# A change to a kernel

A Trainium2 kernel in raw Bass. Each change is traced through the code before it is run; then its result is given, and at the end why.

## The inputs

From the reference program:

~~~python
kernel_name = 'mk_early_fusion_d1_tok_img512_r4_da41ed'
~~~

The reference program's inputs, by name, type and shape:

~~~text
x: float32 [128, 3, 176, 208]
txt: float32 [128, 32, 128]
L0_tok_W: float32 [128, 768]
L0_tok_b: float32 [128]
L0_tok_cls_token: float32 [1, 1, 128]
L0_tok_pos_emb: float32 [1, 144, 1]
L0_attn_We1: float32 [128, 256]
L0_attn_be1: float32 [256]
L0_attn_We2: float32 [256, 128]
L0_attn_be2: float32 [128]
L0_attn_Wk1: float32 [128, 256]
L0_attn_bk1: float32 [256]
L0_attn_Wk2: float32 [256, 128]
L0_attn_bk2: float32 [128]
L0_ffn_Wr: float32 [128, 8]
L0_ffn_W1: float32 [8, 128, 512]
L0_ffn_b1: float32 [8, 512]
L0_ffn_W2: float32 [8, 512, 128]
L0_ffn_b2: float32 [8, 128]
~~~

## The kernel

This version passes the check below. Parts that the changes do not touch are left out, as marked.

~~~python
import concourse.bass as bass
from concourse import mybir
from contextlib import ExitStack
import numpy as np
IMGS = 128
PATCHES = 143
TXT = 32
TOK = 1 + PATCHES + TXT
HALF = TOK // 2
D = 128
PK = 6
PAIRS = IMGS // 2
SIDE = 112
REST = TOK - SIDE
STARTS = (0, TOK + REST, SIDE)
WIDE = STARTS[1] + 128
HTW = 416
XD = D + 8
JUNK = -1e30
HID = 256
DA = 64
E = 8
F = 512
FT = F // 128
CAP = 1024
CH = CAP // 128
COLS = 2 * IMGS
BLK = COLS // 128
EPS = 1e-5
GRP = 128 // E
FOLDS = 4
GN = HALF * COLS // GRP
LATE = 8
EARLY = PAIRS - LATE
PARTS = (2 * SIDE * EARLY // GRP, 2 * REST * EARLY // GRP, 2 * SIDE * LATE // GRP, 2 * REST * LATE // GRP)
HI_BITS = 14
LO_BITS = 16
HI_STEPS = HI_BITS // 2
STEPS = (HI_BITS + LO_BITS) // 2
LOOK = 5
HE = E // 2
RING = 3
TW = HALF + 2
def fusion_program(nc, x, txt, tok_w, tok_b, cls, pos, w_up, b_up, w_e2, w_e2t, b_e2, b_e2t, w_kq, b_kq,
# ... lines 45 to 47 left out
    ALU = mybir.AluOpType
    ACT = mybir.ActivationFunctionType
    AX = mybir.AxisListType
    out_pairs = out.rearrange("(t m) n d -> t m n d", m=2)
    rows_dram = out.rearrange("i n d -> (i n) d")
    xm_dram = nc.dram_tensor("xm_dram", (IMGS * TOK, D), mybir.dt.float32, kind="Internal").ap()
    xm_pairs = xm_dram.rearrange("(t m n) d -> t m n d", m=2, n=TOK)
    ab_dram = [nc.dram_tensor(name, (E, SIDE, 2, n), mybir.dt.float32, kind="Internal").ap()
               for name, n in (("ab_early", EARLY), ("ab_late", LATE))]
    rest_dram = [nc.dram_tensor(name, (E, 2 * REST, n), mybir.dt.float32, kind="Internal").ap()
                 for name, n in (("rest_early", EARLY), ("rest_late", LATE))]
    ctx = ExitStack()
    with ctx:
        def sb(name, shape, dt=f32):
            return ctx.enter_context(nc.sbuf_tensor(name, shape, dt))
        def sem(name):
            return ctx.enter_context(nc.semaphore(name))
        ident_s = sb("ident_s", [128, 128])
# ... lines 66 to 84 left out
        bup_s = sb("bup_s", [128, 4])
        we2_s = sb("we2_s", [128, 2, XD])
        be2_s = sb("be2_s", [128, XD])
        we2t_s = sb("we2t_s", [D, 2, 128])
        be2t_s = sb("be2t_s", [D, 128])
        turn_w = sb("turn_w", [128, XD])
        wkq_s = sb("wkq_s", [128, 2, 128])
        bkq_s = sb("bkq_s", [128, 1])
        wr_s = sb("wr_s", [D, E])
        sizes = (PK * D, PK * D, PK * 2 * PATCHES, PK * 2 * PATCHES, 4 * TOK, 4 * TOK)
# ... lines 95 to 102 left out
        w1_s = sb("w1_s", [D, E, F])
        b1_s = sb("b1_s", [128, E, FT])
        w2_s = sb("w2_s", [128, E, FT, D])
        b2_s = sb("b2_s", [128, E, D])
        xs = sb("xs", [128, 2, PK, 2 * PATCHES])
        xs_hi, xs_lo = [p.rearrange("p (k n) -> p k n", k=PK) for p in part[2:4]]
        shared = sb("shared", [128, 2 * FT * 512])
        hid = shared[:, 0:4 * WIDE].rearrange("p (m n) -> p m n", m=4)
        hT = shared[:, 4 * WIDE:4 * WIDE + 2 * HTW].rearrange("p (k n) -> p k n", k=2)
        at = 4 * WIDE + 2 * HTW
        h0 = shared[:, at:at + 6 * XD].rearrange("p (k c d) -> p k c d", k=2, c=3)
        at += 6 * XD
        prob = shared[:, at:at + 3 * TOK].rearrange("p (c k) -> p c k", c=3)
        st1 = sb("st1", [128, 3, 6])
        mv1 = sb("mv1", [128, 3, 2])
        rs1 = sb("rs1", [128, 2, 3])
        xn = sb("xn", [128, 3, D])
        xnT_hi = sb("xnT_hi", [D, 2 * TOK], f32r)
        xnT_lo = sb("xnT_lo", [D, 2 * TOK], f32r)
        hid_hi, hid_lo = [p.rearrange("p (m n) -> p m n", m=2) for p in part[4:6]]
        kT = sb("kT", [DA, 2 * TOK])
        qT = sb("qT", [DA, WIDE])
        emb = sb("emb", [128, 3, XD])
        nmax = sb("nmax", [128, 3])
        rsum = sb("rsum", [128, 3])
        rinv = sb("rinv", [128, 3])
        side_T = sb("side_T", [SIDE, 3, 128])
        rest_T = sb("rest_T", [128, 3, 128])
        h1 = sb("h1", [128, 2, 3, XD])
        st2 = sb("st2", [128, 3, 6])
        mv2 = sb("mv2", [128, 3, 2])
        rs2 = sb("rs2", [128, 2, 3])
        shift = sb("shift", [128, 2, 3])
        minus_s = sb("minus_s", [128, 3])
# ... lines 137 to 179 left out
        first = sb("first", [128, BLK, E])
# ... lines 181 to 187 left out
        CT = CH * 128
# ... lines 189 to 196 left out
        B = [ctx.enter_context(nc.psum_tensor(f"bank{n}", [128, 512], f32)) for n in range(8)]
# ... lines 198 to 223 left out
        s_kq = sem("kq_done")
        s_k = sem("kT_ready")
        s_q = sem("qT_ready")
        s_em = sem("emb_done")
        s_emb = sem("emb_ready")
        s_sc = sem("scores_done")
# ... lines 230 to 308 left out
        NW = 14
        NL = 10
        def slot16(t, par):
            return 8 * (t - par) + 16
        def slot96(t, par):
            return 48 * (t - par) + 96
        def wait(eng, s, value):
            if not isinstance(value, int) or value > 0:
                eng.wait_ge(s, value)
        def steps(eng, step):
            for t in range(-3, 2):
                step(t, t % 2)
            with eng.Fori(2, PAIRS - 7, 2) as i:
                step(i, 0)
                step(i + 1, 1)
            for t in range(PAIRS - 6, PAIRS + 1):
                step(t, t % 2)
        def there(t):
            return not isinstance(t, int) or 0 <= t < PAIRS
        def product(pe, to, w_hi, w_lo, x_hi, x_lo, start, stop):
            pe.matmul(to, w_lo, x_hi, start=start, stop=False)
            pe.matmul(to, w_hi, x_hi, start=False, stop=False)
            return pe.matmul(to, w_hi, x_lo, start=False, stop=stop)
        def looked_up(e):
            return B[6:8] if e < LOOK else B[0:2]
        def table_bank(k):
            return B[5 - k % 2][:, 0:2 * BLK * (HALF + 1)].rearrange("p (e b n) -> p e b n", e=2, b=BLK)
        def chunk(rows, c):
            return rows[:, STARTS[c]:STARTS[c] + 128]
        UP = [B[2], B[3], B[4], B[6]]
        REST_AT = (0, 2, 1)
        block = ctx.enter_context(nc.Block())
        @block.sync
        def _(sp):
            def load_x(t, par):
                wait(sp, s_xl, 2 * t - 2)
                sp.dma_start(xs[:, par], x[t]).then_inc(s_x[par], 16)
            def load_txt(t, par):
                wait(sp, s_t0, t - 1)
                sp.dma_start(hT[:, par, 1 + PATCHES:1 + PATCHES + 2 * TXT], txt[t]).then_inc(s_txt[par], 16)
            def store_rows(to, rows, done):
                for m, at, n, c, token in ((0, 0, SIDE, 0, 0), (1, 0, SIDE - 1, 1, 1), (1, SIDE - 1, 1, 1, 0),
                                           (0, 0, REST, 2, SIDE), (1, REST, TXT, 2, 1 + PATCHES),
                                           (1, REST + TXT, REST - TXT, 2, SIDE)):
                    sp.dma_start(to[m, token:token + n], rows[at:at + n, c, 0:D]).then_inc(done, 16)
            def store(t, par):
                wait(sp, s_h1, t + 1)
                store_rows(out_pairs[t], h1[:, par], s_out[par])
            def store_xm(t, par):
                wait(sp, s_xm, t + 1)
                store_rows(xm_pairs[t], xm[:, par], s_xs[par])
# ... lines 360 to 363 left out
            for dst, src in ((tokb_s[:], tok_b), (cls_s[:], cls), (wr_s[:], wr), (turn_w[:, 0:D], ident),
                             (pos_s[:], pos), (ident_s[:], ident), (wup_s[:], w_up), (bup_s[:], b_up),
                             (we2_s[:, :, 0:D], w_e2), (we2t_s[:], w_e2t), (be2_s[:, 0:D], b_e2),
                             (be2t_s[:], b_e2t), (wkq_s[:], w_kq), (bkq_s[:], b_kq)):
# ... lines 368 to 372 left out
            def to_scratch(part, pairs):
                for m in range(2):
                    sp.dma_start(ab_dram[part][:, :, m].rearrange("e p t -> p e t"), lg[0:SIDE, :, m, pairs]
                                 ).then_inc(b_ls, 16)
                sp.dma_start(rest_dram[part].rearrange("e p t -> p e t"), lg[:, :, 2, pairs]
                             ).then_inc(b_ls, 16)
            def by_group(part):
                sp.wait_ge(b_ls, 48 * (part + 1))
                a, b, c = sum(PARTS[0:2 * part]), sum(PARTS[0:2 * part + 1]), sum(PARTS[0:2 * part + 2])
                sp.dma_start(lgs[:, a:b], ab_dram[part].rearrange("e p c t -> e (p c t)").rearrange(
                    "e (k n) -> (e k) n", k=GRP)).then_inc(b_ll, 16)
                sp.dma_start(lgs[:, b:c], rest_dram[part].rearrange("e p t -> e (p t)").rearrange(
                    "e (k n) -> (e k) n", k=GRP)).then_inc(b_ll, 16)
            def by_row(part, first, n):
                ab, rest = ab_dram[part], rest_dram[part]
                low = SIDE - HALF
                for k, m, to, rows in ((0, 0, 0, ab[:, 0:HALF, 0]), (0, 1, 0, ab[:, SIDE - 1:SIDE, 1]),
                                       (0, 1, 1, ab[:, 0:HALF - 1, 1]), (1, 0, 0, ab[:, HALF:SIDE, 0]),
                                       (1, 1, 0, ab[:, HALF - 1:SIDE - 1, 1]), (1, 0, low, rest[:, 0:REST]),
                                       (1, 1, low, rest[:, REST + TXT:2 * REST]),
                                       (1, 1, HALF - TXT, rest[:, REST:REST + TXT])):
                    at = (2 * k + m) * PAIRS + first
                    sp.dma_start(lg_rows[to:to + rows.shape[1], :, at:at + n], rows.rearrange("e p t -> p e t")
                                 ).then_inc(b_lr, 16)
            def step(t, par):
                if there(t + 5):
                    load_x(t + 5, 1 - par)
                if there(t + 4):
                    load_txt(t + 4, par)
                if there(t - 1):
                    store_xm(t - 1, 1 - par)
                if there(t):
                    store(t, par)
                if isinstance(t, int) and t == PAIRS - 4:
                    sp.wait_ge(s_lg, EARLY)
                    to_scratch(0, slice(0, EARLY))
                if isinstance(t, int) and t == PAIRS - 3:
                    by_group(0)
# ... lines 411 to 417 left out
        def _(pe):
            pe.wait_ge(s_wl, 1)
            def project(t, par, half):
                pe.wait_ge(s_xl, 2 * t + 1 + half)
                if half == 0:
                    wait(pe, s_h0, t - 1)
                for k in range(3 * half, 3 * half + 3):
                    last = product(pe, B[par][:, 0:2 * PATCHES], tokw_hi[:, k, :], tokw_lo[:, k, :],
                                   xs_hi[:, k, :], xs_lo[:, k, :], k == 0, k == PK - 1)
                last.then_inc(s_pj[half], 1)
            def centre_router():
                pe.wait_ge(s_w, 16 * NW)
                pe.wait_ge(s_const, 1)
                pe.matmul(B[5][:, 0:E], ones_s[:], wr_s[:], start=True, stop=True).then_inc(s_cs, 1)
                pe.wait_ge(s_wc, 1)
                for m in range(2):
                    pe.matmul(B[7][:, m * E:(m + 1) * E], we2t_s[:, m, :], turn_w[:, D:XD], start=True, stop=True)
                pe.matmul(B[7][:, 2 * E:3 * E], be2t_s[:], turn_w[:, D:XD], start=True, stop=True
                          ).then_inc(s_ew, 1)
            def turn_h(t, par):
                pe.wait_ge(s_hT, t + 1)
                if isinstance(t, int) and t == 0:
                    centre_router()
                    pe.wait_ge(s_wl, 2)
                    pe.wait_ge(s_ht0, 1)
                for c in range(3):
                    last = pe.matmul(B[par][:, c * XD:(c + 1) * XD], chunk(hT[:, par], c), turn_w[:],
                                     start=True, stop=True)
                last.then_inc(s_t0, 1)
            def turn_xn(t):
                pe.wait_ge(s_xn, t + 1)
                for c, rows in ((0, SIDE), (1, SIDE), (2, 128)):
                    last = pe.transpose(B[6][:, STARTS[c]:STARTS[c] + rows], xn[0:rows, c, :],
                                        ident_s[0:rows, 0:rows])
                last.then_inc(s_t1, 1)
            def up(t):
                pe.wait_ge(s_xnl, t + 1)
                for m in range(4):
                    product(pe, UP[m][:, 0:2 * TOK], wup_hi[:, m, :], wup_lo[:, m, :], xnT_hi[:],
                            xnT_lo[:], True, True).then_inc(s_up, 1)
            def keys(t):
                for m in range(2):
                    pe.wait_ge(s_rl[m], t + 1)
                    last = product(pe, B[2][:, 0:2 * TOK], wkq_hi[:, m, :], wkq_lo[:, m, :],
                                   hid_hi[:, m, :], hid_lo[:, m, :], m == 0, m == 1)
                last.then_inc(s_kq, 1)
            def embed(t):
                pe.wait_ge(s_ra, 4 * t + 4)
                wait(pe, s_h1, t)
                if isinstance(t, int) and t == 0:
                    pe.wait_ge(s_ex, 1)
                for c in range(3):
                    for m in range(2):
                        last = pe.matmul(B[7][:, c * XD:(c + 1) * XD],
                                         chunk(hid[:, 2 + m, :], c),
                                         we2_s[:, m, :], start=(m == 0), stop=(m == 1))
                last.then_inc(s_em, 1)
            def scores(t):
                pe.wait_ge(s_k, t + 1)
                pe.wait_ge(s_q, t + 1)
                for m in range(2):
                    last = pe.matmul(B[4][:, m * TOK:(m + 1) * TOK], chunk(qT, m),
                                     kT[:, m * TOK:(m + 1) * TOK], start=True, stop=True)
                last.then_inc(s_sc, 1)
                for m, at, key, n in ((0, 0, 0, TOK), (1, 0, STARTS[1], SIDE), (1, SIDE, TOK, REST)):
                    first = SIDE + m * REST
                    last = pe.matmul(B[5][m * REST:(m + 1) * REST, at:at + n], qT[:, first:first + REST],
                                     kT[:, key:key + n], start=True, stop=True)
                last.then_inc(s_sc, 1)
            def turn_prob(t):
                flat = prob[:].rearrange("p c k -> p (c k)")
                for c in range(3):
                    pe.wait_ge(s_exp, 3 * t + 1 + c)
                    at = c * TOK + (REST if c == 1 else 0)
                    pe.transpose(B[2][0:SIDE, c * 128:(c + 1) * 128], flat[:, at:at + SIDE], ident_s[:])
                    if c == 1:
                        pe.transpose(B[3][:, REST:REST + 128], flat[:, SIDE:SIDE + 2 * REST], ident_s[:])
                for m, to in ((0, 128 + REST), (1, 0)):
                    last = pe.matmul(B[3][m * REST:(m + 1) * REST, to:to + REST], prob[:, 2, SIDE:TOK],
                                     ident_s[:, m * REST:(m + 1) * REST], start=True, stop=True)
                last.then_inc(s_ta, 1)
            def attend(t):
                pe.wait_ge(s_emb, t + 1)
                pe.wait_ge(s_pa, t + 1)
                pe.wait_ge(s_pd, t + 1)
                for m in range(2):
                    to = B[7][:, m * XD:(m + 1) * XD]
                    pe.matmul(to, side_T[:, m, :], emb[0:SIDE, m, :], start=True, stop=False)
                    pe.matmul(to, rest_T[:, REST_AT[m], :], emb[:, 2, :], start=False, stop=True)
                for m in range(2):
                    pe.matmul(B[7][m * REST:(m + 1) * REST, 2 * XD:3 * XD], side_T[:, 2, m * REST:(m + 1) * REST],
                              emb[0:SIDE, m, :], start=True, stop=False)
                pe.matmul(B[7][:, 2 * XD:3 * XD], rest_T[:, REST_AT[2], :], emb[:, 2, :], start=False,
                          stop=True).then_inc(s_o, 1)
            def step(t, par):
                if there(t):
                    keys(t)
                    embed(t)
                    scores(t)
                if there(t + 3):
                    project(t + 3, 1 - par, 0)
                if there(t + 2):
                    turn_h(t + 2, par)
                if there(t):
                    turn_prob(t)
                if there(t + 1):
                    turn_xn(t + 1)
                if there(t):
                    attend(t)
                if there(t + 1):
                    up(t + 1)
                if there(t + 3):
                    project(t + 3, 1 - par, 1)
            steps(pe, step)
            pe.wait_ge(s_const, 2)
            def turn_spread(n):
                pe.wait_ge(b_sp, n)
                pe.transpose(B[n % 2][:, 0:128], spread[:], ident_s[:]).then_inc(b_sT, 1)
            turn_spread(1)
            turn_spread(2)
            pe.matmul(B[3][:, 2:3], group_s[:], rows_s[:], start=True, stop=False)
            with pe.Fori(1, STEPS + 1) as i:
                pe.wait_ge(b_mk, i)
# ... lines 541 to 556 left out
            def prefixes(g):
                if g:
                    pe.wait_ge(b_ch, 2)
                for w, ready in enumerate((b_eq, b_gt)):
                    for e in range(g * HE, (g + 1) * HE):
                        pe.wait_ge(ready, e + 1)
                        for b in range(BLK):
                            at = (e % 2 * BLK + b) * HALF
                            last = pe.matmul(B[2 * w + e % HE // 2][:, at:at + HALF],
                                             gteq[:, w, e, b * 128:(b + 1) * 128], upto_b[:], start=True, stop=True)
                        if e % 2:
                            last.then_inc(b_px, 1)
            def ranks_before_columns(g):
                pe.wait_ge(b_to, 4 * g + 4)
                if g:
                    pe.wait_ge(b_ta, 2)
                to = B[4][:, 0:4 * HE].rearrange("p (w e b) -> p w e b", w=2, e=HE)
                pe.matmul(to[:, :, :, 0], before_b[:], totals[:, g, :, :, 0], start=True, stop=True)
                pe.matmul(to[:, :, :, 1], before_b[:], totals[:, g, :, :, 1], start=True, stop=False)
                pe.matmul(to[:, :, :, 1], ones_b[:], totals[:, g, :, :, 0], start=False, stop=True)
                for b in range(BLK):
                    last = pe.matmul(B[4][:, 4 * HE:5 * HE], ones_b[:], totals[:, g, 1, :, b],
                                     start=(b == 0), stop=(b == BLK - 1))
                last.then_inc(b_pf, 1)
            def prefix_changes(k):
                pe.wait_ge(b_ch, k + 1)
                if k >= 2:
                    pe.wait_ge(b_ta, k - 1)
                of, to = chosen[:, k % 2], table_bank(k)
                pe.matmul(to[:, :, 0, 0:HALF], change_b, of[:, :, 0, :], start=True, stop=True)
                pe.matmul(to[:, :, 1, 0:HALF], change_b, of[:, :, 1, :], start=True, stop=False)
                pe.matmul(to[:, :, 1, 0:HALF], wrap_b, of[:, :, 0, :], start=False, stop=True)
                pe.matmul(to[:, :, 0, HALF], last_b, of[:, :, 0, HALF - 1], start=True, stop=True)
                pe.matmul(to[:, :, 1, HALF], last_b, of[:, :, 1, HALF - 1], start=True, stop=False)
                pe.matmul(to[:, :, 1, HALF], first_b, of[:, :, 0, HALF - 1], start=False, stop=True
                          ).then_inc(b_df, 1)
# ... lines 593 to 631 left out
            def val_logits(e):
                pe.wait_ge(c_gT, 2 * e + 2)
                for c in range(CH):
                    last = pe.matmul(B[0][:, c:c + 1], gT[:, e % 2, c, :], wr_s[:, e:e + 1],
                                     start=True, stop=True)
                last.then_inc(c_v, 1)
            def expert_up(n):
                e, q = n // 2, n % 2
                pe.wait_ge(c_gp, e + 1)
                for f in range(FT):
                    k = n * FT + f
                    cols = slice(f * 128, (f + 1) * 128)
                    if k >= 4:
                        pe.wait_ge(c_ge, k - 3)
                    product(pe, B[2 + k % 4][:, :], w1_hi[:, e % 2, cols], w1_lo[:, e % 2, cols],
                            gT_hi[:, e % 2, 4 * q:4 * q + 4, :], gT_lo[:, e % 2, 4 * q:4 * q + 4, :],
                            True, True).then_inc(c_up, 1)
# ... lines 649 to 677 left out
        def _(act):
            def round_x(t, par, half):
                act.wait_ge(s_x[par], slot16(t, par))
                wait(act, s_pj[half], t)
                part = slice(3 * half, 3 * half + 3)
                act.copy(xs_hi[:, part, :], xs[:, par, part, :]).then_inc(s_xh, 1)
            def keep_hT(t, par):
                act.wait_ge(s_pj[1], t + 1)
                act.wait_ge(s_txt[par], slot16(t, par))
                wait(act, s_t0, t - 1)
                to = hT[:, par, 1:1 + 2 * (TOK + TXT - 1)].rearrange("p (m n) -> p m n", m=2)
                act.activation(to[:, :, 0:PATCHES],
                               B[par][:, 0:2 * PATCHES].rearrange("p (m n) -> p m n", m=2),
                               ACT.Identity, bias=tokb_s[:]).then_inc(s_hT, 1)
            def relus(t):
                for m in range(4):
                    act.wait_ge(s_up, 4 * t + 1 + m)
                    wait(act, s_rl[m] if m < 2 else s_em, t)
                    act.activation(hid[:, m, 0:2 * TOK], UP[m][:, 0:2 * TOK], ACT.Relu,
                                   bias=bup_s[:, m:m + 1]).then_inc(s_ra, 1)
                    if m < 2:
                        act.wait_ge(s_ra, 4 * t + 1 + m)
                        wait(act, s_kq, t)
                        act.copy(hid_hi[:, m, :], hid[:, m, 0:2 * TOK]).then_inc(s_rh, 1)
            def keep_k(t):
                act.wait_ge(s_kq, t + 1)
                wait(act, s_sc, 2 * t)
                act.activation(kT[:], B[2][0:DA, 0:2 * TOK], ACT.Identity,
                               bias=bkq_s[0:DA, :]).then_inc(s_k, 1)
            def normalise_h1(t, par):
                act.wait_ge(s_sh, t + 1)
                wait(act, s_xs[par], slot96(t - 2, par))
                for c in range(3):
                    last = act.activation(xm[:, par, c, :], h1[:, par, c, 0:D], ACT.Identity,
                                          bias=shift[:, 1, c:c + 1], scale=rs2[:, 1, c:c + 1])
                last.then_inc(s_xm, 1)
            def exps(t):
                wait(act, s_ta, t)
                wait(act, s_ri, t)
                for c in range(3):
                    if c != 1:
                        act.wait_ge(s_nm, 2 * t + 1 + c // 2)
                    scored = B[4][:, c * TOK:(c + 1) * TOK] if c < 2 else B[5][:, 0:TOK]
                    act.activation(prob[:, c, :], scored, ACT.Exp, bias=nmax[:, c:c + 1],
                                   accum_out=rsum[:, c:c + 1]).then_inc(s_exp, 1)
            def keep_side_T(t):
                act.wait_ge(s_ta, t + 1)
                wait(act, s_o, t)
                act.copy(side_T[:], B[2][0:SIDE, 0:384].rearrange("p (c q) -> p c q", c=3)).then_inc(s_pa, 1)
            def keep_xnT(t):
                act.wait_ge(s_t1, t + 1)
                wait(act, s_up, 4 * t)
                act.copy(xnT_hi[:], B[6][:, 0:2 * TOK]).then_inc(s_xnT, 1)
            def step(t, par):
                if there(t + 2):
                    keep_hT(t + 2, par)
                if there(t):
                    keep_k(t)
                if there(t - 1):
                    normalise_h1(t - 1, 1 - par)
                if there(t + 3):
                    round_x(t + 3, 1 - par, 1)
                if there(t):
                    exps(t)
                    keep_side_T(t)
                if there(t + 1):
                    keep_xnT(t + 1)
                if there(t + 4):
                    round_x(t + 4, par, 0)
                if there(t + 1):
                    relus(t + 1)
# ... lines 749 to 756 left out
            act.wait_ge(b_ll, 64)
            act.activation(prs[:], lgs[:], ACT.Exp, bias=ngown[:]).then_inc(b_ps, 1)
            def count(numbers, i):
                act.activation(reach[:, 2, :], numbers, ACT.Sign, bias=cand[:, 2:3], scale=-1.0,
                               accum_out=cnt[:, 2:3]).then_inc(b_cs, 1)
                act.wait_ge(b_fo, i)
                act.activation(folded[:], B[4][:, 0:GN // FOLDS], ACT.Identity,
                               accum_out=cnt[:, 1:2]).then_inc(b_cf, 1)
# ... lines 765 to 783 left out
            def keep_totals(g):
                for n in range(4):
                    act.wait_ge(b_px, 4 * g + n + 1)
                    act.copy(totals[:, g, n // 2, n % 2 * 2:n % 2 * 2 + 2, :],
                             B[n][:, 0:2 * BLK * HALF].rearrange("p (e b n) -> p e b n", e=2, b=BLK)[:, :, :, HALF - 1]
                             ).then_inc(b_to, 1)
            def keep_table(k):
                act.wait_ge(b_df, k + 1)
                act.copy(table[:, 2 * k:2 * k + 2, :, 0:HALF + 1], table_bank(k)).then_inc(b_ta, 1)
# ... lines 793 to 798 left out
            def keep_gT(e):
                if e >= 2:
                    act.wait_ge(c_gp, e - 1)
                    act.wait_ge(c_v, e - 1)
                for q in range(2):
                    act.wait_ge(c_t, 2 * e + q + 1)
                    act.copy(gT[:, e % 2, 4 * q:4 * q + 4, :], B[q][:].rearrange("p (c n) -> p c n", c=4)
                             ).then_inc(c_gT, 1)
                act.wait_ge(c_v, e + 1)
                act.activation(vexp[:, e, :], B[0][:, 0:CH], ACT.Exp, bias=ngmax[:, e:e + 1]
                               ).then_inc(c_ve, 1)
            act.wait_ge(s_w2, 16 * NL)
            keep_gT(0)
            for n in range(2 * E):
                if n >= 2:
                    act.wait_ge(c_dn, n - 1)
                for f in range(FT):
                    k = n * FT + f
                    act.wait_ge(c_up, k + 1)
                    act.activation(act1[:, n % 2, f, :], B[2 + k % 4][:, :], ACT.Gelu,
                                   bias=b1_s[:, n // 2, f:f + 1]).then_inc(c_ge, 1)
                if n % 2 == 0 and n // 2 + 1 < E:
                    keep_gT(n // 2 + 1)
        @block.vector
        def _(dve):
            dve.memset(ones_s[:], 1.0)
            dve.memset(ones_b[:], 1.0)
            dve.memset(half_s[:], -0.5)
            dve.memset(eps_s[:], EPS)
            dve.memset(rest_T[:], 0.0)
            dve.memset(hid[:, 2:4, 2 * TOK:WIDE], 0.0)
            dve.memset(hT[:, :, 2 * TOK:WIDE], 0.0)
            dve.memset(qT[:, 2 * TOK:WIDE], 0.0)
            dve.memset(minus_s[:], -1.0).then_inc(s_const, 1)
            dve.wait_ge(s_wt, 16)
            dve.tensor_copy(tokw_hi[:], tokw_s[:]).then_inc(s_wh, 1)
            dve.wait_ge(s_wh, 1)
            dve.tensor_tensor(tokw_lo[:], tokw_s[:], tokw_hi[:].bitcast(f32), ALU.subtract).then_inc(s_wl, 1)
            dve.wait_ge(s_w, 16 * NW)
            split = ((wup_s, wup_hi, wup_lo), (wkq_s, wkq_hi, wkq_lo))
            for w, w_hi, w_lo in split:
                last = dve.tensor_copy(w_hi[:], w[:])
            last.then_inc(s_wh, 1)
            dve.wait_ge(s_wh, 2)
            for w, w_hi, w_lo in split:
                last = dve.tensor_tensor(w_lo[:], w[:], w_hi[:].bitcast(f32), ALU.subtract)
            last.then_inc(s_wl, 1)
            dve.wait_ge(s_cs, 1)
            dve.scalar_tensor_tensor(out=turn_w[:, D:XD], in0=B[5][:, 0:E], scalar=-1.0 / D, in1=wr_s[:],
                                     op0=ALU.mult, op1=ALU.add).then_inc(s_wc, 1)
            dve.wait_ge(s_ew, 1)
            dve.tensor_copy(we2_s[:, :, D:XD], B[7][:, 0:2 * E].rearrange("p (m e) -> p m e", m=2))
            dve.tensor_copy(be2_s[:, D:XD], B[7][:, 2 * E:3 * E]).then_inc(s_ex, 1)
            dve.wait_ge(s_ex, 1)
            def split_hid1(t):
                dve.wait_ge(s_rh, 2 * t + 2)
                dve.tensor_tensor(hid_lo[:, 1, :], hid[:, 1, 0:2 * TOK], hid_hi[:, 1, :].bitcast(f32),
                                  ALU.subtract).then_inc(s_rl[1], 1)
            def split_xnT(t):
                dve.wait_ge(s_xnT, t + 1)
                dve.tensor_tensor(xnT_lo[:], B[6][:, 0:2 * TOK], xnT_hi[:].bitcast(f32),
                                  ALU.subtract).then_inc(s_xnl, 1)
            def keep_q(t):
                dve.wait_ge(s_kq, t + 1)
                wait(dve, s_sc, 2 * t)
                dve.tensor_scalar(qT[:, 0:2 * TOK], B[2][DA:2 * DA, 0:2 * TOK], bkq_s[DA:2 * DA, :], None,
                                  ALU.add).then_inc(s_q, 1)
            def keep_emb(t):
                dve.wait_ge(s_em, t + 1)
                wait(dve, s_o, t)
                dve.tensor_tensor(emb[:], B[7][:, 0:3 * XD].rearrange("p (c d) -> p c d", c=3),
                                  be2_s[:].unsqueeze(1).to_broadcast([128, 3, XD]),
                                  ALU.add).then_inc(s_emb, 1)
            def maxima(t):
                wait(dve, s_exp, 3 * t)
                dve.wait_ge(s_sc, 2 * t + 1)
                dve.tensor_reduce(nmax[:, 0:2], B[4][:, 0:2 * TOK].rearrange("p (c k) -> p c k", c=2),
                                  AX.X, ALU.max, negate=True).then_inc(s_nm, 1)
                dve.wait_ge(s_sc, 2 * t + 2)
                dve.tensor_reduce(nmax[:, 2:3], B[5][:, 0:TOK], AX.X, ALU.max, negate=True).then_inc(s_nm, 1)
            def stats(rows, st, s_st):
                for c in range(3):
                    last = dve.bn_stats(st[:, c, :], rows[:, c, 0:D])
                last.then_inc(s_st, 1)
            def mean_variance(t, st, mv, s_st, used, s_mv):
                dve.wait_ge(s_const, 1)
                if used is not None:
                    wait(dve, used, t)
                dve.wait_ge(s_st, t + 1)
                for c in range(3):
                    last = dve.bn_aggr(mv[:, c, :], st[:, c, :])
                last.then_inc(s_mv, 1)
            def turned(par):
                return B[par][:, 0:3 * XD].rearrange("p (c d) -> p c d", c=3)
            def stats_h0(t, par):
                wait(dve, s_xn, t)
                dve.wait_ge(s_t0, t + 1)
                stats(turned(par), st1, s_st1)
            def normalise_h0(t, par):
                wait(dve, s_t1, t)
                dve.wait_ge(s_r1[1], t + 1)
                for c in range(3):
                    last = dve.tensor_scalar(xn[:, c, :], turned(par)[:, c, 0:D], mv1[:, c, 0:1],
                                             rs1[:, 1, c:c + 1], ALU.subtract, ALU.mult)
                last.then_inc(s_xn, 1)
            def keep_h0(t, par):
                dve.wait_ge(s_t0, t + 1)
                wait(dve, s_h1, t - 1)
                dve.tensor_tensor(h0[:, par], turned(par), pos_s[:], ALU.add).then_inc(s_h0, 1)
            def keep_rest_T(t):
                dve.wait_ge(s_ta, t + 1)
                wait(dve, s_o, t)
                flat = rest_T[:].rearrange("p c q -> p (c q)")
                dve.tensor_copy(flat[0:REST, 0:192], B[3][0:REST, REST:REST + 192])
                dve.tensor_copy(flat[REST:128, 192:384], B[3][REST:128, 0:192]).then_inc(s_pd, 1)
                dve.reciprocal(rinv[:], rsum[:]).then_inc(s_ri, 1)
            def residual(t, par):
                dve.wait_ge(s_ri, t + 1)
                wait(dve, s_out[par], slot96(t - 2, par))
                wait(dve, s_xm, t - 1)
                wait(dve, s_lg, t - 1)
                dve.wait_ge(s_o, t + 1)
                for c in range(3):
                    last = dve.scalar_tensor_tensor(out=h1[:, par, c, :], in0=B[7][:, c * XD:(c + 1) * XD],
                                                    scalar=rinv[:, c:c + 1], in1=h0[:, par, c, :],
                                                    op0=ALU.mult, op1=ALU.add)
                last.then_inc(s_h1, 1)
                dve.wait_ge(s_h1, t + 1)
                stats(h1[:, par], st2, s_st2)
                mean_variance(t, st2, mv2, s_st2, s_sh, s_mv2)
            def step(t, par):
                if there(t):
                    keep_q(t)
                    maxima(t)
                if there(t):
                    keep_emb(t)
                if there(t + 2):
                    stats_h0(t + 2, par)
                if there(t):
                    keep_rest_T(t)
                if there(t + 2):
                    mean_variance(t + 2, st1, mv1, s_st1, None, s_mv1)
                if there(t + 1):
                    split_xnT(t + 1)
                if there(t):
                    residual(t, par)
                if there(t + 1):
                    split_hid1(t + 1)
                if there(t + 2):
                    normalise_h0(t + 2, par)
                    keep_h0(t + 2, par)
                if isinstance(t, int) and t == PAIRS - 3:
                    dve.wait_ge(s_lg, EARLY)
                    dve.tensor_reduce(pmax[:, 0], lg[:, :, :, 0:EARLY], AX.XY, ALU.max)
# ... lines 953 to 962 left out
            dve.memset(rows_s[:], GN / 2)
            dve.tensor_scalar(ngroup_s[:], group_s[:], -0.5, None, ALU.mult).then_inc(s_const, 1)
            dve.wait_ge(s_const, 2)
            dve.wait_ge(s_lg, PAIRS)
# ... lines 967 to 978 left out
            def start_search(bits):
                step = 1 << (bits - 2)
                dve.memset(bit[:], float(step))
                for k in range(3):
                    dve.memset(lift[:, k:k + 1], (k + 1) * step / 4)
                    dve.memset(base[:, k:k + 1], (k + 1) * step / 4 - (k == 2) / 2)
                    last = dve.memset(cand[:, k:k + 1], (k + 1) * step - (k == 2) / 2)
                last.then_inc(b_in, 1)
            def count(numbers):
                dve.tensor_scalar(reach[:, 1, :], numbers, cand[:, 1:2], None, ALU.is_ge).then_inc(b_mk, 1)
                dve.tensor_scalar(reach[:, 0, :], numbers, cand[:, 0:1], None, ALU.is_ge, ALU.add,
                                  accum_out=cnt[:, 0:1]).then_inc(b_ct, 1)
            def search(numbers, t, first, last):
                def step(i, ends):
                    dve.wait_ge(b_tt, i)
                    dve.tensor_scalar(met[:], B[3][:, 0:3], float(CAP), None, ALU.is_ge, ALU.add,
                                      accum_out=gain[:]).then_inc(b_kb, 1)
                    dve.wait_ge(b_kb, i)
                    dve.scalar_tensor_tensor(out=cand[:], in0=gain[:].to_broadcast([128, 3]), scalar=bit[:],
                                             in1=base[:], op0=ALU.mult, op1=ALU.add).then_inc(b_ca, 1)
                    dve.scalar_tensor_tensor(out=t, in0=gain[:], scalar=bit[:], in1=t, op0=ALU.mult,
                                             op1=ALU.add).then_inc(b_tu, 1)
                    dve.wait_ge(b_ca, i)
                    if not ends:
                        count(numbers)
                    dve.wait_ge(b_tu, i)
                    dve.tensor_scalar(bit[:], bit[:], 0.25, None, ALU.mult)
                    dve.tensor_scalar(lift[:], lift[:], 0.25, None, ALU.mult).then_inc(b_nx, 1)
                    dve.wait_ge(b_nx, i)
                    dve.scalar_tensor_tensor(out=base[:], in0=lift[:], scalar=t, in1=low[:], op0=ALU.add,
                                             op1=ALU.add).then_inc(b_ba, 1)
                    dve.wait_ge(b_ba, i)
                count(numbers)
# ... lines 1012 to 1043 left out
            def compare(g):
                for to, op, ready in ((eq, ALU.is_equal, b_eq), (gt, ALU.is_gt, b_gt)):
                    for e in range(g * HE, (g + 1) * HE):
                        dve.tensor_scalar(to[:, e, :], prb[:, e, :], limit[:, e:e + 1], None, op).then_inc(ready, 1)
            def first_ranks(g):
                dve.wait_ge(b_pf, g + 1)
# ... lines 1050 to 1075 left out
            def columns_begun(e):
                if e >= 2:
                    dve.wait_ge(b_lo, e - 1)
                for b in range(BLK):
                    last = dve.tensor_scalar(begun[:, e % 2, b, :], rank_u[:], first[:, b, e:e + 1], None,
                                             ALU.is_ge)
                last.then_inc(b_be, 1)
# ... lines 1083 to 1118 left out
            def split_inputs(e):
                if e >= 2:
                    dve.wait_ge(c_up, 2 * FT * (e - 1))
                dve.tensor_copy(w1_hi[:, e % 2, :], w1_s[:, e, :])
                dve.wait_ge(c_gT, 2 * e + 2)
                dve.tensor_copy(gT_hi[:, e % 2], gT[:, e % 2]).then_inc(c_hr, 1)
                dve.wait_ge(c_hr, e + 1)
                dve.tensor_tensor(w1_lo[:, e % 2, :], w1_s[:, e, :], w1_hi[:, e % 2, :].bitcast(f32), ALU.subtract)
                dve.tensor_tensor(gT_lo[:, e % 2], gT[:, e % 2], gT_hi[:, e % 2].bitcast(f32),
                                  ALU.subtract).then_inc(c_gp, 1)
            def values(e):
                dve.wait_ge(c_ve, e + 1)
                dve.tensor_scalar(val[:, e, :], vexp[:, e, :], pinv[:, e:e + 1], None, ALU.mult
                                  ).then_inc(c_va, 1)
            def weigh(n):
# ... lines 1134 to 1137 left out
                dve.tensor_tensor(y[:, n % 4], B[6 + n % 2][:].rearrange("p (c d) -> p c d", c=4),
                                  b2_s[:, e, :].unsqueeze(1).to_broadcast([128, 4, D]),
                                  ALU.add).then_inc(c_yb, 1)
                dve.wait_ge(c_yb, n + 1)
                dve.wait_ge(c_va, e + 1)
# ... lines 1143 to 1159 left out
        def _(pool):
            pool.wait_ge(s_const, 1)
            def split_x(t, par, half):
                pool.wait_ge(s_xh, 2 * t + 1 + half)
                part = slice(3 * half, 3 * half + 3)
                pool.tensor_tensor(xs_lo[:, part, :], xs[:, par, part, :], xs_hi[:, part, :].bitcast(f32),
                                   ALU.subtract).then_inc(s_xl, 1)
            def split_hid0(t):
                pool.wait_ge(s_rh, 2 * t + 1)
                pool.tensor_tensor(hid_lo[:, 0, :], hid[:, 0, 0:2 * TOK], hid_hi[:, 0, :].bitcast(f32),
                                   ALU.subtract).then_inc(s_rl[0], 1)
            def rstd(t, mv, rs, s_r):
                pool.tensor_tensor(rs[:, 0, :], mv[:, :, 1], eps_s[:, 0:3], ALU.add).then_inc(s_r[0], 1)
                pool.wait_ge(s_r[0], t + 1)
                pool.tensor_tensor(rs[:, 1, :], rs[:, 0, :], half_s[:, 0:3], ALU.pow).then_inc(s_r[1], 1)
            def shifts(t):
                pool.tensor_tensor(shift[:, 0, :], mv2[:, :, 0], minus_s[:], ALU.mult).then_inc(s_mm, 1)
                pool.wait_ge(s_mm, t + 1)
                pool.wait_ge(s_r2[1], t + 1)
                pool.tensor_tensor(shift[:, 1, :], shift[:, 0, :], rs2[:, 1, :], ALU.mult).then_inc(s_sh, 1)
            def keep_logits(t, par):
                pool.wait_ge(s_r2[1], t + 1)
                at = bass.ds(t, 1) if not isinstance(t, int) else slice(t, t + 1)
                pool.tensor_tensor(lg[:, :, :, at].rearrange("p e c t -> p c (e t)"), h1[:, par, :, D:XD],
                                   rs2[:, 1, :].unsqueeze(2).to_broadcast([128, 3, E]), ALU.mult
                                   ).then_inc(s_lg, 1)
            def step(t, par):
                if there(t + 3):
                    split_x(t + 3, 1 - par, 1)
                if there(t + 4):
                    split_x(t + 4, par, 0)
                if there(t + 2):
                    pool.wait_ge(s_mv1, t + 3)
                    wait(pool, s_xn, t + 2)
                    rstd(t + 2, mv1, rs1, s_r1)
                if there(t + 1):
                    split_hid0(t + 1)
                if there(t):
                    pool.wait_ge(s_mv2, t + 1)
                    wait(pool, s_xm, t)
                    rstd(t, mv2, rs2, s_r2)
                    shifts(t)
                    keep_logits(t, par)
            split_x(0, 0, 0)
            steps(pool, step)
            for par in range(2):
                pool.wait_ge(s_xs[par], 96 * (PAIRS // 2))
                pool.wait_ge(s_out[par], 96 * (PAIRS // 2))
            def gather(e):
                pool.wait_ge(b_ro, e + 1)
                if e >= RING:
                    pool.wait_ge(c_t, 2 * (e - RING) + 2)
                for c in range(CH):
                    pool.indirect_dma_start(out=g[:, e % RING, c, :], out_offset=None, in_=xm_dram,
                                            in_offset=bass.IndirectOffsetOnAxis(ap=row[:, e, c:c + 1], axis=0)
                                            ).then_inc(c_g[e % RING], 16)
            def add_rows(n):
                e, q = n // 2, n % 2
                pool.wait_ge(c_y, n + 1)
                if q == 0 and e >= 1:
                    pool.wait_ge(c_sc[(e - 1) % 2], 16 * CH * ((e - 1) // 2 + 1))
                for c in range(4):
                    pool.indirect_dma_start(out=rows_dram, in_=y[:, n % 4, c, :], in_offset=None,
                                            out_offset=bass.IndirectOffsetOnAxis(
                                                ap=row[:, e, 4 * q + c:4 * q + c + 1], axis=0),
                                            compute_op=ALU.add).then_inc(c_sc[e % 2], 16)
            for e in range(RING):
                gather(e)
# ... lines 1228 to 1234 left out
def kernel(x, txt, L0_tok_W, L0_tok_b, L0_tok_cls_token, L0_tok_pos_emb, L0_attn_We1, L0_attn_be1,
# ... lines 1236 to 1240 left out
    def a(v):
        return np.asarray(v)
    def tiles(v, n):
        return v.reshape((n, 128) + v.shape[1:]).swapaxes(0, 1)
    p = a(x).reshape(PAIRS, 2, 3, 11, 16, 13, 16).transpose(0, 4, 6, 2, 1, 3, 5)
    p = p.reshape(PAIRS, PK, 128, 2, PATCHES).transpose(0, 2, 1, 3, 4)
    first = SIDE - 1
# ... lines 1248 to 1253 left out
    for at in (0, 128 - TXT):
# ... lines 1255 to 1293 left out
    args = [nc.dram_tensor(k, v.shape, mybir.dt.from_np(v.dtype), kind="ExternalInput").ap()
            for k, v in ins.items()]
    out = nc.dram_tensor("out", (IMGS, TOK, D), mybir.dt.float32, kind="ExternalOutput").ap()
# ... lines 1297 to 1300 left out
~~~

## The check

Each version is built for the chip and then run in the instruction-level simulator with its race detector on. The run must end, and the outputs must be finite and agree with the reference within bounds. A version can fail by a data race, a semaphore race, a deadlock, NaN or inf, wrong values, a read of memory that it has not written, or a refusal by the build. The simulator fills memory that was never written with NaN and refuses most reads of bytes that still belong to an earlier tile.

## Change 1, to the kernel above

~~~diff
--- before.py
+++ after.py
@@ -112,7 +112,8 @@
         at = 4 * WIDE + 2 * HTW
         h0 = shared[:, at:at + 6 * XD].rearrange("p (k c d) -> p k c d", k=2, c=3)
         at += 6 * XD
-        prob = shared[:, at:at + 3 * TOK].rearrange("p (c k) -> p c k", c=3)
+        prob_flat = shared[:, at:at + 3 * TOK + REST]
+        prob = prob_flat[:, 0:3 * TOK].rearrange("p (c k) -> p c k", c=3)
         st1 = sb("st1", [128, 3, 6])
         mv1 = sb("mv1", [128, 3, 2])
         rs1 = sb("rs1", [128, 2, 3])
@@ -120,8 +121,8 @@
         xnT_hi = sb("xnT_hi", [D, 2 * TOK], f32r)
         xnT_lo = sb("xnT_lo", [D, 2 * TOK], f32r)
         hid_hi, hid_lo = [p.rearrange("p (m n) -> p m n", m=2) for p in part[4:6]]
-        kT = sb("kT", [DA, 2 * TOK])
-        qT = sb("qT", [DA, WIDE])
+        kT = sb("kT", [128, SIDE + TOK])
+        qT = sb("qT", [128, WIDE])
         emb = sb("emb", [128, 3, XD])
         nmax = sb("nmax", [128, 3])
         rsum = sb("rsum", [128, 3])
@@ -333,6 +334,8 @@
             return B[6:8] if e < LOOK else B[0:2]
         def table_bank(k):
             return B[5 - k % 2][:, 0:2 * BLK * (HALF + 1)].rearrange("p (e b n) -> p e b n", e=2, b=BLK)
+        def attended(c):
+            return B[5][:, 0:XD] if c == 1 else B[7][:, c * XD:(c + 1) * XD]
         def chunk(rows, c):
             return rows[:, STARTS[c]:STARTS[c] + 128]
         UP = [B[2], B[3], B[4], B[6]]
@@ -477,37 +480,33 @@
                 pe.wait_ge(s_q, t + 1)
                 for m in range(2):
                     last = pe.matmul(B[4][:, m * TOK:(m + 1) * TOK], chunk(qT, m),
-                                     kT[:, m * TOK:(m + 1) * TOK], start=True, stop=True)
+                                     kT[:, m * SIDE:m * SIDE + TOK], start=True, stop=True)
                 last.then_inc(s_sc, 1)
-                for m, at, key, n in ((0, 0, 0, TOK), (1, 0, STARTS[1], SIDE), (1, SIDE, TOK, REST)):
-                    first = SIDE + m * REST
-                    last = pe.matmul(B[5][m * REST:(m + 1) * REST, at:at + n], qT[:, first:first + REST],
-                                     kT[:, key:key + n], start=True, stop=True)
-                last.then_inc(s_sc, 1)
+                pe.matmul(B[5][:, 0:TOK], chunk(qT, 2), kT[:, 0:TOK], start=True, stop=True).then_inc(s_sc, 1)
             def turn_prob(t):
-                flat = prob[:].rearrange("p c k -> p (c k)")
                 for c in range(3):
                     pe.wait_ge(s_exp, 3 * t + 1 + c)
                     at = c * TOK + (REST if c == 1 else 0)
-                    pe.transpose(B[2][0:SIDE, c * 128:(c + 1) * 128], flat[:, at:at + SIDE], ident_s[:])
+                    pe.transpose(B[2][0:SIDE, c * 128:(c + 1) * 128], prob_flat[:, at:at + SIDE], ident_s[:])
                     if c == 1:
-                        pe.transpose(B[3][:, REST:REST + 128], flat[:, SIDE:SIDE + 2 * REST], ident_s[:])
+                        pe.transpose(B[3][:, REST:REST + 128], prob_flat[:, SIDE:SIDE + 2 * REST], ident_s[:])
                 for m, to in ((0, 128 + REST), (1, 0)):
-                    last = pe.matmul(B[3][m * REST:(m + 1) * REST, to:to + REST], prob[:, 2, SIDE:TOK],
+                    at = 2 * TOK + SIDE - m * REST
+                    last = pe.matmul(B[3][:, to:to + REST], prob_flat[:, at:at + 128],
                                      ident_s[:, m * REST:(m + 1) * REST], start=True, stop=True)
                 last.then_inc(s_ta, 1)
             def attend(t):
                 pe.wait_ge(s_emb, t + 1)
                 pe.wait_ge(s_pa, t + 1)
+                for m in range(2):
+                    pe.matmul(attended(m), side_T[:, m, :], emb[0:SIDE, m, :], start=True, stop=False)
                 pe.wait_ge(s_pd, t + 1)
                 for m in range(2):
-                    to = B[7][:, m * XD:(m + 1) * XD]
-                    pe.matmul(to, side_T[:, m, :], emb[0:SIDE, m, :], start=True, stop=False)
-                    pe.matmul(to, rest_T[:, REST_AT[m], :], emb[:, 2, :], start=False, stop=True)
+                    pe.matmul(attended(m), rest_T[:, REST_AT[m], :], emb[:, 2, :], start=False, stop=True)
                 for m in range(2):
-                    pe.matmul(B[7][m * REST:(m + 1) * REST, 2 * XD:3 * XD], side_T[:, 2, m * REST:(m + 1) * REST],
+                    pe.matmul(attended(2)[m * REST:(m + 1) * REST], side_T[:, 2, m * REST:(m + 1) * REST],
                               emb[0:SIDE, m, :], start=True, stop=False)
-                pe.matmul(B[7][:, 2 * XD:3 * XD], rest_T[:, REST_AT[2], :], emb[:, 2, :], start=False,
+                pe.matmul(attended(2), rest_T[:, REST_AT[2], :], emb[:, 2, :], start=False,
                           stop=True).then_inc(s_o, 1)
             def step(t, par):
                 if there(t):
@@ -702,8 +701,10 @@
             def keep_k(t):
                 act.wait_ge(s_kq, t + 1)
                 wait(act, s_sc, 2 * t)
-                act.activation(kT[:], B[2][0:DA, 0:2 * TOK], ACT.Identity,
-                               bias=bkq_s[0:DA, :]).then_inc(s_k, 1)
+                for m in range(2):
+                    last = act.activation(kT[m * DA:(m + 1) * DA, m * SIDE:m * SIDE + TOK],
+                                          B[2][0:DA, m * TOK:(m + 1) * TOK], ACT.Identity, bias=bkq_s[0:DA, :])
+                last.then_inc(s_k, 1)
             def normalise_h1(t, par):
                 act.wait_ge(s_sh, t + 1)
                 wait(act, s_xs[par], slot96(t - 2, par))
@@ -828,7 +829,9 @@
             dve.memset(rest_T[:], 0.0)
             dve.memset(hid[:, 2:4, 2 * TOK:WIDE], 0.0)
             dve.memset(hT[:, :, 2 * TOK:WIDE], 0.0)
-            dve.memset(qT[:, 2 * TOK:WIDE], 0.0)
+            dve.memset(qT[:], 0.0)
+            dve.memset(kT[:], 0.0)
+            dve.memset(prob_flat[:, 3 * TOK:], 0.0)
             dve.memset(minus_s[:], -1.0).then_inc(s_const, 1)
             dve.wait_ge(s_wt, 16)
             dve.tensor_copy(tokw_hi[:], tokw_s[:]).then_inc(s_wh, 1)
@@ -861,7 +864,10 @@
             def keep_q(t):
                 dve.wait_ge(s_kq, t + 1)
                 wait(dve, s_sc, 2 * t)
-                dve.tensor_scalar(qT[:, 0:2 * TOK], B[2][DA:2 * DA, 0:2 * TOK], bkq_s[DA:2 * DA, :], None,
+                for m in range(2):
+                    dve.tensor_scalar(qT[m * DA:(m + 1) * DA, m * TOK:(m + 1) * TOK],
+                                      B[2][DA:2 * DA, m * TOK:(m + 1) * TOK], bkq_s[DA:2 * DA, :], None, ALU.add)
+                dve.tensor_scalar(kT[DA:2 * DA, 0:SIDE], B[2][0:DA, STARTS[1]:2 * TOK], bkq_s[0:DA, :], None,
                                   ALU.add).then_inc(s_q, 1)
             def keep_emb(t):
                 dve.wait_ge(s_em, t + 1)
@@ -919,7 +925,7 @@
                 wait(dve, s_lg, t - 1)
                 dve.wait_ge(s_o, t + 1)
                 for c in range(3):
-                    last = dve.scalar_tensor_tensor(out=h1[:, par, c, :], in0=B[7][:, c * XD:(c + 1) * XD],
+                    last = dve.scalar_tensor_tensor(out=h1[:, par, c, :], in0=attended(c),
                                                     scalar=rinv[:, c:c + 1], in1=h0[:, par, c, :],
                                                     op0=ALU.mult, op1=ALU.add)
                 last.then_inc(s_h1, 1)
@@ -1188,12 +1194,12 @@
                     split_x(t + 3, 1 - par, 1)
                 if there(t + 4):
                     split_x(t + 4, par, 0)
+                if there(t + 1):
+                    split_hid0(t + 1)
                 if there(t + 2):
                     pool.wait_ge(s_mv1, t + 3)
                     wait(pool, s_xn, t + 2)
                     rstd(t + 2, mv1, rs1, s_r1)
-                if there(t + 1):
-                    split_hid0(t + 1)
                 if there(t):
                     pool.wait_ge(s_mv2, t + 1)
                     wait(pool, s_xm, t)
~~~

### Trace

1. The hunks, in order.
- `prob_flat` is a view of `shared` with 64 more columns; `prob` is its first 528.
- `kT` becomes [128, 288] and `qT` becomes [128, 368].
- `attended(c)` names B[5] for c=1, and B[7] for c=0 and c=2.
- `scores`: K=128 operands, one matmul for chunk 2 into B[5].
- `turn_prob`: the last two matmuls write all 128 rows of B[3].
- `attend`: the side matmuls of c=0 and c=1 move ahead of the `s_pd` wait; c=1 goes to B[5].
- `keep_k`: two activations from B[2].
- Memsets cover all of `qT`, all of `kT` and the `prob_flat` tail.
- `keep_q`: two `qT` writes and a new `kT` write from B[2], then `s_q`.
- `residual` reads `attended(c)`.
- Pool: `split_hid0(t + 1)` moves ahead of `rstd(t + 2)`.

2. Space. TOK=176, SIDE=112, REST=64, STARTS=(0,240,112), WIDE=368, XD=136. `prob_flat` starts at 1472+832+816=3120 and ends at 3120+528+64=3712, below the 4096 columns of `shared`. `kT` shrinks by 64 columns, and `qT` keeps its 368 columns per partition. It fits.

3. Are scores still the same numbers? `keep_k` puts image 0 keys in `kT[0:64, 0:176]` and image 1 keys in `kT[64:128, 112:288]`. DVE puts B[2] columns 240..351 (image 1 keys 64..175, counted by column) in `kT[64:128, 0:112]`. `qT` holds image 0 in its low half at 0..175 and image 1 in its high half at 176..351, zeros elsewhere.
- Chunk 0, queries 0..127: the high half is zero, so only image 0 keys count.
- Chunk 1, queries 240..367: the low half is zero, and `kT[:, 112:288]` gives image 1 keys in order.
- Chunk 2, queries 112..239: rows 0..63 use image 0; rows 64..127 use image 1 keys 64..175, then 0..63. The removed matmuls gave the same rotated order, with keys from 240 and then 176.
The values agree.

4. Could a zero half hold NaN? `dve.memset(qT[:], 0.0)` and `dve.memset(kT[:], 0.0)` precede `s_const`. PE waits `s_const` in `centre_router` before any `keys`, so ACT's `kT` write behind `s_kq` is ordered after the memset. Later writes never touch the zero parts. Closed.

5. `turn_prob`. For m=0, `at`=464 and the operand is 464..591, whose last 64 columns are the memset tail. For m=1, `at`=400 and the operand is 400..527. Output row j at column q is `prob_flat[64m+q, at+j]`. Thus m=0 rows 0..63 in columns 192..255 and m=1 rows 64..127 in columns 0..63 are the old values. `keep_rest_T` reads `B[3][0:REST, 64:256]` and `B[3][REST:128, 0:192]`, so the extra quarters are not read. The c=1 transposes read prob columns already covered by `s_exp`. Closed.

6. Does `attend` lose a partial sum? After the early side matmuls, c=0 is open in B[7] and c=1 is open in B[5]. The Trainium skill's PSUM page says a first matmul clears the written bits of the bank and the quadrants written; here the banks differ. The c=2 starts in B[7] come after c=0's stop, and their two halves own different quadrants. The accumulation is sound.

7. Who still needs B[5] or B[7]? Early writes to B[7] follow `s_emb`, after DVE read the embeddings. `side_T` is behind `s_pa`. PE passed `s_exp` at 3t+3, so maxima and the c=2 exponent have read B[5]. The next B[5] write is `scores(t+1)`, behind `embed(t+1)` with `wait(pe, s_h1, t + 1)`, which is met when `residual(t)` has read B[5]. At t=0 `centre_router`'s B[5] value has already been read, before `s_wc`. At t=63 the same waits apply, and later users of B[5] come after the reductions finish. Closed.

8. Does the Pool reorder form a cycle? At t=-1, `split_hid0(0)` wants `s_rh`≥1, from `relus(0)`. That needs `up(0)` and `xn` of pair 0, which uses `rstd(0)` from Pool step -2. At middle t, `s_rh`≥2t+3 needs `up(t+1)`, `attend(t)`, `s_pd`, `s_pa` and `split_xnT(t+1)`; DVE reaches all of these before `normalise_h0(t+2)`, the consumer of the moved `rstd(t+2)`. ACT's `normalise_h1(t-1)` needs `s_sh`≥t, issued in Pool step t-1. `residual(t)` needs only that `s_sh` as well. At t=62 `split_hid0(63)` follows the same chain, and at t=63 it is absent. No cycle.

9. Counts. `scores` still increments `s_sc` twice. `keep_k` and `keep_q` each increment once, on their last instruction, and `scores` waits for both. The DVE and ACT writes to `kT` are disjoint in rows 64..127 (0..111 against 112..287). Both wait `s_sc`≥2t, so the old keys have been read. Operands start at partitions 0 or 64, and each pointer bias shares its input's start partition.

10. Reads of B[2]. ACT, behind `act.wait_ge(s_kq, t + 1)`, reads `B[2][0:DA, m * TOK:(m + 1) * TOK]`, partitions 0..63. Before the change DVE read only `B[2][DA:2 * DA, ...]`, partitions 64..127, so the engines held different quadrants. The new instruction reads `B[2][0:DA, STARTS[1]:2 * TOK]`: partitions 0..63, columns 240..351, the very quadrants and partly the very bytes of ACT's m=1 read. Is there a wait between them?

11. DVE's waits in `keep_q` are `s_kq`≥t+1 and `s_sc`≥2t, the same two as ACT's. DVE never waits for `s_k`, and ACT does not wait for `s_q` before reading B[2]. For t=0 both start at `s_kq`=1; for t=30 at 31; for t=63 at 64. The two 64-partition `qT` instructions in front only delay DVE; they order nothing against ACT. The Trainium skill's PSUM page states that any two different engines on one bank and quadrant at once raise a collision, a ScalarE read with a VectorE read included, with wrong data for the readers. No printed line orders the pair.

12. Could timing keep them apart? DVE does roughly two 176-element reads first, while ACT does its m=0 read and then m=1; the new DVE read lands near the end of ACT's m=1 read. `keep_hT(t + 2)` ahead of `keep_k(t)` can shift ACT further. That is a margin set by durations, not a line. The remaining doubt is whether the detector reports two reads that conflict only through the bank.

13. Weighing. Scores, probabilities, accumulation, B[5] reuse, the zero fills and the Pool order all close. The one open place is the unordered ACT and DVE read of B[2], partitions 0..63, possible at every pair from the first. The forecast is a PSUM bank conflict, held with moderate confidence because the two accesses are reads.

Verdict before the run: it fails with a data race (chance of passing: 44 in 100).

### Result

The version failed with a data race.

~~~text
PsumBankConflict: PSUM bank conflict (core 0): Activation READ(bank2) and the earlier DVE READ(bank2) both use PSUM bank 2, partitions 0-31, and nothing orders them: the earlier instruction is DVE instruction #45 and engine Activation is only synchronized with DVE instructions through #38.
Prior Instruction I-3187 : DVE TensorScalarPtr out=[dt.float32@kT_set+18432:[[288, 64], [1, 112]]] in=[dt.float32@bank2_set+240:[[512, 64], [1, 112]], dt.float32@bkq_s_set:[[1, 64], [1, 1]]] op0=AluOpType.add reverse0=False op1=AluOpType.bypass reverse1=False apply_transpose=False is_tensor_scalar_addr=False is_scalar_tensor_tensor=False is_tensor_tensor_scan=False negate_second_output=False  update:S[qT_ready]++1
Current Instruction I-2334 : ACT Activation wait:S[kq_done]>=1 out=[dt.float32@kT_set:[[288, 64], [1, 176]]] in=[dt.float32@bank2_set:[[512, 64], [1, 176]], dt.float32@bkq_s_set:[[1, 64], [1, 1]], 1, 0] func=ActivationFunctionType.Identity 
~~~

## Trying a fix

Steps 10 and 11 found this fault. DVE I-3187 is the new `kT` write, reading bank 2 from column 240 and raising `qT_ready`; ACT I-2334 is the m=0 read of `keep_k`. They share partitions 0-31, and ACT is synchronized only through DVE #38, before #45.

~~~diff
--- before.py
+++ after.py
@@ -868,4 +868,5 @@
                     dve.tensor_scalar(qT[m * DA:(m + 1) * DA, m * TOK:(m + 1) * TOK],
                                       B[2][DA:2 * DA, m * TOK:(m + 1) * TOK], bkq_s[DA:2 * DA, :], None, ALU.add)
+                dve.wait_ge(s_k, t + 1)
                 dve.tensor_scalar(kT[DA:2 * DA, 0:SIDE], B[2][0:DA, STARTS[1]:2 * TOK], bkq_s[0:DA, :], None,
                                   ALU.add).then_inc(s_q, 1)
~~~

`s_k` rises after both ACT reads, so DVE enters partitions 0..63 afterwards. PE awaits `s_q` before `turn_prob` rewrites B[2], and the next `s_k` increment follows through `keys(t + 1)`. The wait adds no cycle: `keep_k` does not need this `s_q`, and `maxima` already depended on `s_k` through `scores`. No count or space changes. The remaining risk is a second fault hidden in the `attend` or Pool changes, which trace cleanly. Chance of passing: 88 in 100.

The patched version passed the check.

The run confirms that one wait on `s_k` in front of the new `kT` write closes the reported conflict; the patched version was not run on a chip. The patch cures the fault with order between the two engines' reads. It gives up the overlap of that read with the reads in `keep_k`, and keeps the rest of change 1.

## Why change 1 failed

The Trainium skill's PSUM page gives the rule: a ScalarE read with a VectorE read on one bank and quadrant at once raises an error on the chip and mostly returns wrong data, whichever columns they touch. Before the change the differing quadrants protected these lines. On the chip the pair does harm only when the two reads overlap in time; no chip run is shown here.

The trace in hindsight. The forecast was right, by the right cause. Steps 10 and 11 decided it.

Step 8 is inexact where it says that `residual(t)` needs only `s_sh` from Pool: it also waits for `s_lg` ≥ t - 1, which comes from an earlier Pool step, so its finding of no cycle stands.

Step 12 guessed at durations. Its doubt, whether the detector reports two reads that meet only in a bank, is settled: it does, and for columns 0 to 175 against 240 to 351, with no byte shared. Step 10 stressed the m=1 activation; the message names the m=0 one, and the m=1 activation had the same missing order. Steps 3 to 9 found nothing else; the patched version keeps those score, transpose, accumulation and Pool changes, which supports their closings in the simulator.

To carry over. When a change adds an access to a PSUM bank, read or write, list the other engines' accesses to that bank by 32-partition quadrant, reads included, and find what orders each pair that shares one, by one wait or by a chain of them, even where the columns are disjoint.
